# A change to a kernel

A Trainium2 kernel in raw Bass. Each change is traced through the code before it is run; then its result is given, and at the end why.

## The inputs

The reference program's inputs, by name, type and shape:

~~~text
x: float32 [32, 128, 128]
itok_B_0_8: int32 [32]
fside_Bx8_0: float32 [32, 8]
condB_sharedgateprob: float32 [32]
L0_cond_W1: float32 [10, 128, 32]
L0_cond_b1: float32 [10, 32]
L0_cond_W2: float32 [10, 32, 128]
L0_cond_b2: float32 [10, 128]
L0_cond_gamma: float32 [10, 128]
L0_cond_beta: float32 [10, 128]
L0_attn_W_in: float32 [4, 512, 128]
L0_attn_conv_w: float32 [4, 256, 4]
L0_attn_conv_b: float32 [4, 256]
L0_attn_W_x: float32 [4, 40, 256]
L0_attn_W_dt: float32 [4, 256, 8]
L0_attn_b_dt: float32 [4, 256]
L0_attn_A_log: float32 [4, 256, 16]
L0_attn_Dp: float32 [4, 256]
L0_attn_W_out: float32 [4, 128, 256]
L0_attn_ln_w: float32 [4, 128]
L0_attn_ln_b: float32 [4, 128]
L0_cond2_Wg: float32 [8, 128, 512]
L0_cond2_Wu: float32 [8, 128, 512]
L0_cond2_Wd: float32 [8, 512, 128]
L0_cond2_Sg: float32 [128, 512]
L0_cond2_Su: float32 [128, 512]
L0_cond2_Sd: float32 [512, 128]
L0_ffn_wg: float32 [128, 8]
L0_ffn_w_gate: float32 [8, 128, 512]
L0_ffn_w_down: float32 [8, 512, 128]
~~~

## The kernel

This version passes the check below. Parts that the changes do not touch are left out, as marked.

~~~python
import concourse.bass as bass
from concourse import mybir
from contextlib import ExitStack
NSEQ, T, D = 32, 128, 128
NL, DI, NS, NTAP = 4, 256, 16, 4
DTR = 8
NX = 2 * NS + DTR
G = 4
NG = NSEQ // G
TOK = G * T
NH = DI // 128
NIT = NL * NG
ADP, NLANG = 32, 10
NE, F, NF = 8, 512, 4
NE1 = NE + 1
CAP = 2 * NSEQ * T // NE
NSLOT = NE * CAP
# ... lines 18 to 24 stand in the diff
CLEAD = 2
# ... lines 26 to 34 stand in the diff
ALU, ACT, AX = mybir.AluOpType, mybir.ActivationFunctionType, mybir.AxisListType
ds = bass.ds
def setup_phase(nc, A, K, M):
    ctx = ExitStack()
    with ctx:
        def sb(name, shape, dt=f32):
            return ctx.enter_context(nc.sbuf_tensor(name, shape, dt))
        def sem(name):
            return ctx.enter_context(nc.semaphore(name))
        NAB = 4
        ids = sb("ids", [1, NSEQ], i32)
        xg = [sb(f"xg{p}", [128, G, D]) for p in range(NAB)]
        w12 = [sb(f"ad_w12{p}", [128, G, ADP + D + 1]) for p in range(NAB)]
        gb = [sb(f"ad_gb{p}", [128, G, 2, D]) for p in range(NAB)]
        xT = sb("ad_xT", [128, TOK])
        hT = sb("ad_hT", [64, TOK])
        y = sb("ad_y", [128, G, D])
        nrm = sb("ad_nrm", [128, G, D])
        stats = sb("ad_stats", [128, G, 6])
        mv = sb("ad_mv", [128, G, 2])
        vare = sb("ad_vare", [128, G])
        rstd = sb("ad_rstd", [128, G])
        spare = sb("ad_spare", [128, 1])
        wraw = sb("wraw", [128, NL, DI])
        cwb = sb("cwb", [128, NL * NTAP * DI])
        psT = ctx.enter_context(nc.psum_tensor("ad_psT", [128, 512], f32))
        psH = ctx.enter_context(nc.psum_tensor("ad_psH", [128, 512], f32))
        psA = ctx.enter_context(nc.psum_tensor("ad_psA", [128, 512], f32))
        ids_ld, raw_ld, w_ld, moe_ld, ad_ld = sem("ids_ld"), sem("raw_ld"), sem("w_ld"), sem("moe_ld"), [sem(f"ad_ld{p}") for p in range(NAB)]
        cst, tapped, xTd, xTc, hTd, hTc, summed = (sem(n) for n in ("cst", "tapped", "xTd", "xTc", "hTd", "hTc", "summed"))
        ysum, stat, var_ok, rstd_ok, normed, placed, pch, a_ok = (
            sem(n) for n in ("ysum", "stat", "var_ok", "rstd_ok", "normed", "placed", "pch", "a_ok"))
        NAD = 1 + 2 * G
        with nc.Block() as block:
            @block.sync
            def _(sp):
                sp.dma_start(ids[:, :], A["ids"]).then_inc(ids_ld, 16)
                sp.wait_ge(ids_ld, 16)
                sp.sem_inc(placed, CR)
                def load(j, p):
                    g = NAB * j + p
                    sp.wait_ge(placed, CR + g + 1 - NAB)
                    sp.dma_start(xg[p][:, :, :], A["x"][ds(g * G, G), :, :].rearrange("b t d -> t b d")).then_inc(ad_ld[p], 16)
                    for q in range(G):
                        lid = sp.value_load(ids[0:1, ds(g * G + q, 1)], min_val=0, max_val=NLANG - 1)
                        one = ds(lid, 1)
                        sp.dma_start(w12[p][:, q, :], A["W12"][one, :, :].rearrange("o h a -> (o h) a")).then_inc(ad_ld[p], 16)
                        sp.dma_start(gb[p][:, q, :, :], A["gb"][one, :, :].broadcast_to([128, 2, D])).then_inc(ad_ld[p], 16)
# ... lines 83 to 90 left out
            def _(act):
                act.dma_start(wraw[:, :, :], A["W_inT"][:, :, 0:DI].rearrange("l m d -> m l d")).then_inc(raw_ld, 16)
                act.dma_start(cwb[:, :], A["conv_wT"].rearrange("l k d -> (l k d)").unsqueeze(0).broadcast_to([128, NL * NTAP * DI])).then_inc(raw_ld, 16)
# ... lines 94 to 99 left out
                act.dma_start(K["wbc"][:, 0:NE, :], A["gateT"].rearrange("e b -> (e b)").unsqueeze(0).broadcast_to([128, NE * NSEQ]).rearrange("p (e b) -> p e b", e=NE)).then_inc(moe_ld, 16)
                act.dma_start(K["sgp"][:, :], A["sgate"].broadcast_to([128, NSEQ])).then_inc(moe_ld, 16)
# ... lines 102 to 121 left out
            def _(pool):
# ... lines 123 to 129 left out
                link(pool.memset(K["ident"][:, :], 0.0))
                link(pool.affine_select(out=K["ident"][:, :], in_=K["ident"][:, :], compare_op=ALU.not_equal, fill=1.0,
# ... lines 132 to 137 left out
                for q in range(3):
                    link(pool.affine_select(out=M["sel"][:, :, :], in_=M["sel"][:, :, :], compare_op=ALU.not_equal, fill=1.0,
                                            base=-32 * q, pattern=[[-1, 2 * NS], [0, 128]], channel_multiplier=1))
                pool.wait_ge(raw_ld, 32)
                for l in range(NL):
                    for k in range(NTAP):
                        pool.tensor_tensor(M["taps"][:, l, k, :], wraw[:, l, :], cwb[:, (l * NTAP + k) * DI:(l * NTAP + k + 1) * DI], ALU.mult)
                with pool.Fori(0, NG) as g:
                    pool.wait_ge(stat, CR + g + 1)
                    pool.tensor_tensor(vare[:, :], mv[:, :, 1], K["eps"][:, :], ALU.add).then_inc(var_ok, 1)
# ... lines 148 to 150 left out
            def _(pe):
# ... lines 152 to 155 left out
                def adapter(j, p):
# ... lines 157 to 159 left out
                    for q in range(G):
                        ins = pe.transpose(psT[:, q * T:(q + 1) * T], xg[p][:, q, :], K["ident"][:, :])
# ... lines 162 to 176 left out
            def _(dve):
# ... lines 178 to 181 left out
                dve.tensor_scalar(M["negA"][:, :, :], M["negA"][:, :, :], -1.0, None, ALU.mult)
                dve.wait_ge(moe_ld, 16 * 3)
                dve.tensor_scalar(K["wbc"][:, NE, :], K["sgp"][:, :], -1.0, 1.0, ALU.mult, ALU.add).then_inc(a_ok, 1)
                dve.wait_ge(a_ok, 2)
                dve.tensor_tensor(K["wbc"][:, 0:NE, :], K["wbc"][:, 0:NE, :], K["wbc"][:, NE, :].unsqueeze(1).broadcast_to([128, NE, NSEQ]), ALU.mult).then_inc(a_ok, 1)
                dve.wait_ge(a_ok, 3)
                dve.tensor_copy(K["wbc"][:, NE, :], K["sgp"][:, :])
                def adapter(j, p):
                    g = NAB * j + p
                    dve.wait_ge(summed, CR + g + 1)
                    dve.tensor_tensor(y[:, :, :], xg[p][:, :, :], psA[:, :].rearrange("p (q d) -> p q d", q=G), ALU.add).then_inc(ysum, 1)
# ... lines 193 to 196 left out
                    dve.wait_ge(normed, CR + 2 * g + 1)
                    dve.memset(spare[:, :], 0.0)
                    for q in range(G):
                        ins = dve.bn_aggr(mv[:, q, :], stats[:, q, :])
                    ins.then_inc(stat, 1)
                    dve.wait_ge(stat, CR + g + 1)
                    for q in range(G):
                        ins = dve.scalar_tensor_tensor(out=nrm[:, q, :], in0=y[:, q, :], scalar=mv[:, q, 0:1], in1=gb[p][:, q, 0, :], op0=ALU.subtract, op1=ALU.mult)
                    ins.then_inc(normed, 1)
                    dve.wait_ge(normed, CR + 2 * g + 2)
                    dve.wait_ge(rstd_ok, CR + g + 1)
                    for q in range(G):
                        ins = dve.scalar_tensor_tensor(out=K["h_res"][:, ds(g * G + q, 1), :].rearrange("p o d -> p (o d)"), in0=nrm[:, q, :], scalar=rstd[:, q:q + 1], in1=gb[p][:, q, 1, :], op0=ALU.mult, op1=ALU.add)
                    ins.then_inc(placed, 1)
                with dve.Fori(0, NG // NAB) as j:
                    for p in range(NAB):
                        adapter(j, p)
def mamba_phase(nc, A, K, M):
    ctx = ExitStack()
    with ctx:
        def sb(name, shape, dt=f32):
            return ctx.enter_context(nc.sbuf_tensor(name, shape, dt))
        def sem(name):
            return ctx.enter_context(nc.semaphore(name))
        taps, wz, wx, wdt, wo, par, negA, sel, xnT = (M[n] for n in ("taps", "wz", "wx", "wdt", "wo", "par", "negA", "sel", "xnT"))
        h_res, ident = K["h_res"], K["ident"]
        wcur = sb("wcur", [128, NTAP + 1, DI])
        wxcur = sb("wxcur", [128, NH, NX])
        wdcur = sb("wdcur", [64, DI])
        parc = sb("parc", [128, 8])
        Acur = [sb(f"Acur{p}", [128, NH * NS]) for p in range(2)]
        stats = sb("stats", [128, G, 6])
        mv = sb("mv", [128, G, 2])
        vare = sb("vare", [128, G])
        rstd = sb("rstd", [128, G])
        spare = sb("spare", [128, 1])
        xc = sb("xc", [128, G, D])
        u = sb("u", [128, NH, TOK])
        sz = [sb(f"sz{p}", [128, NH, TOK]) for p in range(2)]
        dt = [sb(f"dt{p}", [128, NH, G, T]) for p in range(2)]
        dtu = [sb(f"dtu{p}", [128, NH, TOK]) for p in range(2)]
        diag = sb("diag", [128, NH, 128])
        bc3 = [sb(f"bc3{p}", [96, TOK], bf16) for p in range(2)]
        xd = sb("xd", [64, TOK])
        mid = sb("mid", [32, TOK], bf16)
        r1 = sb("r1", [32, TOK])
# ... lines 243 to 254 stand in the diff
                                    "par_ok hi_ok mid_ok mids_ok r1_ok lo_ok exp_ok abs_ok ln_ok dt_ok dtu_ok diag_ok silu_ok ygated zeroed").split())
        def loop(eng, body, first, last):
            first()
            body(0, 0, False, True)
            with eng.Fori(0, (NIT - 2) // 2) as j:
                body(2 * j + 1, 1, True, True)
                body(2 * j + 2, 0, True, True)
            body(NIT - 1, 1, True, False)
            last()
        def use(b, c):
            if isinstance(b, int) and b == NIT - 1:
                c -= OUTP
            if isinstance(b, int) and b <= 0:
                return CR + 1 + (WUSE - 1) * (b + 1) + c - (c > OUTP)
            return CR + WUSE * b + WUSE - 1 + c
        def at_least(eng, sm, v):
            if not (isinstance(v, int) and v <= CR):
                eng.wait_ge(sm, v)
        with nc.Block() as block:
            @block.sync
            def _(sp):
                def weights(i):
                    lay = ds(i // NG, 1)
                    sp.dma_start(wcur[:, 0:NTAP, :], taps[:, lay, :, :].rearrange("p o k d -> p (o k) d")).then_inc(wcur_ld, 16)
                    sp.dma_start(wcur[:, NTAP:NTAP + 1, :], wz[:, lay, :]).then_inc(wcur_ld, 16)
                    sp.dma_start(wxcur[:, :, :], wx[:, ds(i // NG * NH, NH), :]).then_inc(wcur_ld, 16)
                    sp.dma_start(wdcur[32:32 + DTR, :], wdt[32:32 + DTR, lay, :].rearrange("p o d -> p (o d)")).then_inc(wcur_ld, 16)
                weights(0)
                for i in (1, 2):
                    sp.wait_ge(wready, use(i - 2, WUSE - 1))
                    weights(i)
                with sp.Fori(3, NIT) as i:
                    sp.wait_ge(wready, use(i - 2, WUSE - 1))
                    weights(i)
            @block.tensor
            def _(pe):
                for sm in (wready, brep, crep, red, skipped):
                    pe.sem_inc(sm, CR)
                def work(b, c):
                    at_least(pe, wfree, use(b, c))
                def broadcast_B(n, p, k):
                    at_least(pe, dbu, CR + n - 1)
                    pe.matmul(psB[k % 2][:, :], lhsT=sel[:, k, :], rhs=bc3[p][:, :], start=True, stop=True).then_inc(brep, 1)
                def broadcast_C(n, p, k):
                    at_least(pe, ccp, CR + n)
                    pe.matmul(psC[:, :], lhsT=sel[:, NS + k, :], rhs=bc3[p][:, :], start=True, stop=True).then_inc(crep, 1)
                def sum_states(n, p, k):
                    if k + 1 in PAIRED:
                        return
                    if k in PAIRED:
                        pe.wait_ge(paired, CR + (n - k) // NS * len(PAIRED) + PAIRED.index(k) + 1)
# ... lines 306 to 318 stand in the diff
                    if isinstance(b, int):
                        pe.wait_ge(wfree, use(b, OUTP) - 1)
                    else:
                        work(b, OUTP)
                    for q in range(G):
                        for c in range(NH):
                            ins = pe.matmul(psW[:, q * T:(q + 1) * T], lhsT=yg[:, c, q * T:(q + 1) * T],
                                            rhs=wo[:, ds((b - 1) // NG * NH + c, 1), :].rearrange("p o m -> p (o m)"), start=(c == 0), stop=(c == NH - 1))
                    ins.then_inc(wready, 1)
                def transposes(t):
                    pe.wait_ge(centred, CR + t + 1)
                    work(t - 2, 8)
                    for q in range(G):
                        ins = pe.transpose(psW[:, q * T:(q + 1) * T], xc[:, q, :], ident[:, :])
                    ins.then_inc(wready, 1)
                def pre(t, what):
                    b, c = t - 1, int(what[-1] == "1")
                    if what in ("x0", "more_x0", "x1", "more_x1"):
                        if what == "x0":
                            pe.wait_ge(wcur_ld, 64 * (t + 1))
                        if what[0] == "x":
                            work(b, c)
                        half = 0 if what[0] == "x" else NTAP // 2
                        for k in range(half, half + NTAP // 2):
                            ins = pe.matmul(psW[:, :], lhsT=wcur[:, k, c * 128:(c + 1) * 128], rhs=xnT[:, :, k:k + T], start=(k == 0), stop=(k == NTAP - 1))
                        if what[0] == "m":
                            ins.then_inc(wready, 1)
                    if what in ("z0", "z1"):
                        work(b, 2 + c)
                        pe.matmul(psW[:, :], lhsT=wcur[:, NTAP, c * 128:(c + 1) * 128], rhs=xnT[:, :, NTAP - 1:NTAP - 1 + T], start=True, stop=True).then_inc(wready, 1)
                    if what == "bcdt":
                        work(b, 5)
                        pe.wait_ge(silu_ok, CR + t + 1)
                        for c in range(NH):
                            ins = pe.matmul(psW[0:NX, :], lhsT=wxcur[:, c, :], rhs=u[:, c, :], start=(c == 0), stop=(c == NH - 1))
                        ins.then_inc(wready, 1)
                    if what in ("dt0", "dt1"):
                        work(b, 6 + c)
                        pe.matmul(psW[:, :], lhsT=wdcur[32:32 + DTR, c * 128:(c + 1) * 128], rhs=xd[32:32 + DTR, :], start=True, stop=True).then_inc(wready, 1)
                def parts(t):
                    pe.wait_ge(lo_ok, CR + t + 1)
                    pe.wait_ge(mids_ok, CR + t + 1)
                def first():
                    transposes(0)
                    for k in sorted(PE_AT):
# ... lines 364 to 370 stand in the diff
                        broadcast_C(k, 0, k)
                def body(i, p, prev, more):
                    for k in range(NS):
                        n = NS * i + k
                        if k < NS - 1:
# ... lines 376 to 392 stand in the diff
                            broadcast_C(n + CLEAD, p, k + CLEAD)
                        elif more:
                            if k + CLEAD == NS:
                                parts(i + 1)
                            broadcast_C(n + CLEAD, 1 - p, k + CLEAD - NS)
                def last():
                    for k in range(NS - RLAG, NS):
                        sum_states(NS * (NIT - 1) + k, 1, k)
                    pe.wait_ge(ygated, CR + NIT)
                    pe.wait_ge(wfree, use(NIT - 1, OUTP + 1) - 1)
                    for q in range(G):
                        for c in range(NH):
                            ins = pe.matmul(psW[:, q * T:(q + 1) * T], lhsT=yg[:, c, q * T:(q + 1) * T], rhs=wo[:, (NL - 1) * NH + c, :], start=(c == 0), stop=(c == NH - 1))
                    ins.then_inc(wready, 1)
                loop(pe, body, first, last)
            @block.scalar
            def _(act):
                for sm in (par_ok, hi_ok, mids_ok, exp_ok, ln_ok, da, ccp, wfree, silu_ok):
                    act.sem_inc(sm, CR)
                def pre(t, what, p):
                    b, c = t - 1, int(what[-1] == "1")
                    if what == "params":
                        lay = ds(t // NG, 1)
                        at_least(act, diag_ok, CR + t)
                        act.activation(parc[:, :], par[:, lay, :].rearrange("p o v -> p (o v)"), ACT.Copy)
                        act.activation(Acur[p][:, :], negA[:, lay, :].rearrange("p o v -> p (o v)"), ACT.Copy).then_inc(par_ok, 1)
                        act.wait_ge(par_ok, CR + t + 1)
                    if what == "norm":
                        act.wait_ge(wready, use(t - 2, 8) + 1)
                        act.activation(xnT[:, :, NTAP - 1:NTAP - 1 + T], psW[:, :].rearrange("p (q t) -> p q t", q=G), ACT.Identity,
                                       scale=parc[:, 0:1], bias=parc[:, 1:2]).then_inc(wfree, 1)
                    if what in ("x0", "x1"):
                        act.wait_ge(wready, use(b, c) + 1)
                        if c == 0:
                            at_least(act, skipped, CR + t)
                            at_least(act, dtu_ok, CR + t)
                        act.activation(u[:, c, :], psW[:, :], ACT.Identity, bias=parc[:, 2 + c:3 + c]).then_inc(wfree, 1)
                    if what in ("z0", "z1"):
                        act.wait_ge(wready, use(b, 2 + c) + 1)
                        at_least(act, ygated, CR + t - 1)
                        act.activation(sz[p][:, c, :], psW[:, :], ACT.Copy).then_inc(wfree, 1)
                    if what == "silu":
                        act.wait_ge(wfree, use(b, 4))
                        act.activation(u[:, :, :], u[:, :, :], ACT.Silu).then_inc(silu_ok, 1)
                        act.activation(sz[p][:, :, :], sz[p][:, :, :], ACT.Silu)
                        act.preload_act_table_set(LNEXP)
# ... lines 439 to 443 left out
                        act.activation(bc3[p][0:32, :], xd[0:32, :], ACT.Copy).then_inc(hi_ok, 1)
                    if what in ("dt0", "dt1"):
                        act.wait_ge(wready, use(b, 6 + c) + 1)
                        at_least(act, dbu, CR + NS * (t - 1))
                        act.activation(dtu[p][:, c, :], psW[:, :], ACT.Identity, bias=parc[:, 4 + c:5 + c]).then_inc(wfree, 1)
                    if what == "mid":
                        act.wait_ge(mid_ok, CR + t + 1)
                        act.activation(bc3[p][32:64, :], mid[:, :], ACT.Copy).then_inc(mids_ok, 1)
                    if what == "softplus":
                        flat = dt[p][:, :, :, :].rearrange("p c q t -> p (c q t)")
                        act.wait_ge(abs_ok, CR + t + 1)
                        act.activation(flat, flat, ACT.Exp).then_inc(exp_ok, 1)
                        act.wait_ge(exp_ok, CR + t + 1)
                        act.activation(flat, flat, ACT.Ln, bias=1.0).then_inc(ln_ok, 1)
                def copy_C(i, k):
                    n = NS * i + k
                    act.wait_ge(crep, CR + n + 1)
                    at_least(act, prod, CR + n + 1 - NCS)
                    act.activation(crs[k % NCS][:, :], psC[:, :], ACT.Copy).then_inc(ccp, 1)
                def decay(i, p, k):
                    n = NS * i + k
                    if k == 0:
                        act.wait_ge(dt_ok, CR + i + 1)
                    at_least(act, scan, CR + n + 1 - NDA)
                    for c in range(NH):
                        ins = act.activation(dA[k % NDA][:, c, :, 1:T], dt[p][:, c, :, 1:T], ACT.Exp, scale=Acur[p][:, c * NS + k:c * NS + k + 1])
                    ins.then_inc(da, 1)
                def first():
                    for k in range(NS):
                        for what in ACT_AT.get(k, ()):
                            pre(0, what, 0)
                def body(i, p, prev, more):
                    for k in range(NS):
                        copy_C(i, k)
                        if more:
                            for what in ACT_AT.get(k, ()):
                                pre(i + 1, what, 1 - p)
                        decay(i, p, k)
                loop(act, body, first, lambda: None)
            @block.vector
            def _(dve):
                for sm in (lo_ok, mid_ok, dbu, scan, stat, moments, centred, abs_ok, dt_ok, dtu_ok, ygated, diag_ok):
                    dve.sem_inc(sm, CR)
                for b in range(NDA):
                    ins = dve.memset(dA[b][:, :, :, 0:1], 0.0)
                ins.then_inc(zeroed, 1)
# ... lines 490 to 503 stand in the diff
                        at_least(dve, wfree, use(t - 2, 0))
                        for q in range(G):
                            ins = dve.bn_stats(stats[:, q, :], h_res[:, ds(g * G + q, 1), :].rearrange("p o d -> p (o d)"))
                        ins.then_inc(stat, 1)
                        dve.wait_ge(stat, CR + t + 1)
                        at_least(dve, centred, CR + t)
                        dve.memset(spare[:, :], 0.0)
                        for q in range(G):
                            ins = dve.bn_aggr(mv[:, q, :], stats[:, q, :])
                        ins.then_inc(moments, 1)
                    if what == "centre":
                        dve.wait_ge(rstd_ok, CR + t + 1)
                        at_least(dve, wready, use(t - 3, 8) + 1)
                        for q in range(G):
                            ins = dve.tensor_scalar(xc[:, q, :], h_res[:, ds(g * G + q, 1), :].rearrange("p o d -> p (o d)"), mv[:, q, 0:1], rstd[:, q:q + 1], ALU.subtract, ALU.mult)
                        ins.then_inc(centred, 1)
                    if what == "diag":
                        dve.wait_ge(silu_ok, CR + t + 1)
                        at_least(dve, skipped, CR + t)
                        for c in range(NH):
                            ins = dve.tensor_scalar(diag[:, c, :], ident[:, :], parc[:, 6 + c:7 + c], None, ALU.mult)
                        ins.then_inc(diag_ok, 1)
                    if what == "lo":
                        dve.wait_ge(r1_ok, CR + t + 1)
                        at_least(dve, mids_ok, CR + t)
                        dve.tensor_copy(mid[:, :], r1[:, :]).then_inc(mid_ok, 1)
                        dve.wait_ge(mid_ok, CR + t + 1)
                        dve.tensor_tensor(bc3[p][64:96, :], r1[:, :], mid[:, :], ALU.subtract).then_inc(lo_ok, 1)
                    vflat = dtu[p][:, :, :].rearrange("p c t -> p (c t)")
                    dflat = dt[p][:, :, :, :].rearrange("p c q t -> p (c q t)")
                    if what == "abs":
                        dve.wait_ge(wfree, use(t - 1, 8))
                        at_least(dve, da, CR + NS * (t - 1))
                        dve.scalar_tensor_tensor(out=dflat, in0=vflat, scalar=-1.0, in1=vflat, op0=ALU.mult, op1=ALU.min).then_inc(abs_ok, 1)
                    if what == "dt":
                        dve.wait_ge(ln_ok, CR + t + 1)
                        dve.scalar_tensor_tensor(out=dflat, in0=vflat, scalar=0.0, in1=dflat, op0=ALU.max, op1=ALU.add).then_inc(dt_ok, 1)
                        dve.wait_ge(dt_ok, CR + t + 1)
                        dve.tensor_tensor(vflat, dflat, u[:, :, :].rearrange("p c t -> p (c t)"), ALU.mult).then_inc(dtu_ok, 1)
                def gate(i, p):
# ... lines 544 to 550 stand in the diff
                    at = ds((b - 1) % NG * G, G)
                    dve.tensor_tensor(h_res[:, at, :], h_res[:, at, :], psW[:, :].rearrange("p (q d) -> p q d", q=G), ALU.add).then_inc(wfree, 1)
                def first():
                    for t in range(2):
                        for what in ("moments", "centre"):
# ... lines 556 to 563 stand in the diff
                        for what in DVE_AT.get(k, ()):
                            if what == "gate" and prev:
                                gate(i - 1, 1 - p)
                            if what == "residual" and prev:
                                residual(i)
                            if more and what in ("moments", "centre"):
# ... lines 570 to 584 stand in the diff
                    at = slice((NG - 1) * G, NG * G)
                    dve.tensor_tensor(h_res[:, at, :], h_res[:, at, :], psW[:, :].rearrange("p (q d) -> p q d", q=G), ALU.add)
                loop(dve, body, first, last)
            @block.gpsimd
            def _(pool):
                for sm in (prod, paired, rstd_ok, r1_ok):
                    pool.sem_inc(sm, CR)
                def pre(t, what, p):
                    if what == "rstd":
                        pool.wait_ge(moments, CR + t + 1)
                        pool.tensor_tensor(vare[:, :], mv[:, :, 1], K["eps"][:, :], ALU.add).then_inc(var_ok, 1)
                        pool.wait_ge(var_ok, t + 1)
                        at_least(pool, centred, CR + t)
                        pool.tensor_tensor(rstd[:, :], vare[:, :], K["nhalf"][:, :], ALU.pow).then_inc(rstd_ok, 1)
                    if what == "r1":
                        at_least(pool, lo_ok, CR + t)
                        pool.wait_ge(hi_ok, CR + t + 1)
                        pool.tensor_tensor(r1[:, :], xd[0:32, :], bc3[p][0:32, :], ALU.subtract).then_inc(r1_ok, 1)
                def first():
                    pre(0, "rstd", 0)
                    pre(1, "rstd", 1)
                    pre(0, "r1", 0)
                def body(i, p, prev, more):
                    for k in range(NS):
                        n = NS * i + k
                        if more and k == RSTD_AT:
                            pre(i + 2, "rstd", p)
                        if more and k == R1_AT:
                            pre(i + 1, "r1", 1 - p)
                        pool.wait_ge(scan, CR + n + 1)
                        pool.wait_ge(ccp, CR + n + 1)
                        at_least(pool, red, CR + n + 1 - NGB)
                        pool.tensor_tensor(gg[k % NGB][:, :, :], hh[k % NHB][:, :, :], crs[k % NCS][:, :].unsqueeze(1).broadcast_to([128, NH, TOK]), ALU.mult).then_inc(prod, 1)
                        if k in PAIRED:
                            pool.wait_ge(prod, CR + n + 1)
                            pool.tensor_tensor(gg[k % NGB][:, :, :], gg[k % NGB][:, :, :], gg[(k - 1) % NGB][:, :, :], ALU.add).then_inc(paired, 1)
                loop(pool, body, first, lambda: None)
def dense_phase(nc, A, K, x1_sb):
    ctx = ExitStack()
    with ctx:
        def sb(name, shape, dt=f32):
            return ctx.enter_context(nc.sbuf_tensor(name, shape, dt))
        def sem(name):
            return ctx.enter_context(nc.semaphore("d_" + name))
        NST = NE1 * NF
        NXW, NSG, NAC = 3, 3, 3
        DLAG = 2
        wgu, wbc, h_res, ident = K["wgu"], K["wbc"], K["h_res"], K["ident"]
# ... lines 633 to 637 left out
        sg = [sb(f"sg{b}", [128, TOK]) for b in range(NSG)]
        ac = [sb(f"ac{b}", [128, TOK]) for b in range(NAC)]
        cT = sb("cT", [128, TOK])
        zrow = sb("zrow", [128, NSLOT * D // 128 // 8])
        bank = [ctx.enter_context(nc.psum_tensor(f"d_bank{b}", [128, 512], f32)) for b in range(8)]
        psG, psU, psD, psT, psM = bank[0:2], bank[2:4], bank[4], bank[5], bank[6:8]
# ... lines 644 to 649 left out
        def at_least(eng, sm, v):
            if not (isinstance(v, int) and v <= CR):
                eng.wait_ge(sm, v)
# ... lines 653 to 660 left out
        with nc.Block() as block:
# ... lines 662 to 679 left out
            def _(pool):
                pool.sem_inc(scaled, CR)
                pool.memset(zrow[:, :], 0.0).then_inc(zero, 1)
                def body(g, p):
                    for e in range(NE1):
# ... lines 685 to 688 left out
                        pool.tensor_tensor(xw[(NE1 * p + e) % NXW][:, :, :], x1T[p][:, :, :],
                                           wbc[:, e, ds(G * g, G)].unsqueeze(2).broadcast_to([128, G, T]), ALU.mult).then_inc(scaled, 1)
# ... lines 691 to 696 left out
            def _(pe):
                for sm in (trans, gated, upped, summed, logits, tokens):
                    pe.sem_inc(sm, CR)
                def transpose_x(g):
                    pe.wait_ge(x1_ok, CR + g + 1)
                    at_least(pe, xT_ok, CR + g)
                    for q in range(G):
                        ins = pe.transpose(psT[:, q * T:(q + 1) * T], x1g[:, q, :], ident[:, :])
# ... lines 705 to 714 left out
                def post(g):
# ... lines 716 to 721 left out
                    for q in range(G):
                        ins = pe.transpose(psM[1][:, q * T:(q + 1) * T], cT[:, q * T:(q + 1) * T], ident[:, :])
                    ins.then_inc(tokens, 1)
                def body(g, p, prev, more):
                    for r in range(NST):
# ... lines 727 to 738 left out
                        if more and r == 12:
                            transpose_x(g + 1)
                        if prev and r == DLAG + 1:
# ... lines 742 to 749 left out
            def _(act):
# ... lines 751 to 759 left out
                def body(g, p, prev, more):
                    for r in range(NST):
                        n = NST * g + r
                        if prev and r == 8:
# ... lines 764 to 767 left out
                        if more and r == 14:
# ... lines 769 to 774 left out
            def _(dve):
                for sm in (x1_ok, acted, log_ok):
                    dve.sem_inc(sm, CR)
                def residual(g, p):
                    at_least(dve, trans, CR + g)
                    dve.wait_ge(x_ld[p], 16 * (g // 2 + 1) if isinstance(g, int) else 8 * (g - p + 2))
                    dve.tensor_tensor(x1g[:, :, :], xin[p][:, :, :], h_res[:, ds(g * G, G), :], ALU.add)
                    dve.tensor_tensor(x1_sb[:, ds(g * G, G), :], xin[p][:, :, :], h_res[:, ds(g * G, G), :], ALU.add).then_inc(x1_ok, 1)
# ... lines 783 to 785 left out
                def body(g, p, prev, more):
                    for r in range(NST):
                        n = NST * g + r
                        if more and r == 4:
                            residual(g + 1, 1 - p)
                        if prev and r == 8:
# ... lines 792 to 795 left out
                        dve.tensor_tensor(ac[r % NAC][:, :], sg[r % NSG][:, :], psU[r % 2][:, :], ALU.mult).then_inc(acted, 1)
                loop(dve, lambda: residual(0, 0), body, logits_out)
def router_phase(nc, A, K):
    ctx = ExitStack()
    with ctx:
        def sb(name, shape, dt=f32):
            return ctx.enter_context(nc.sbuf_tensor(name, shape, dt))
# ... lines 803 to 812 left out
        psP = ctx.enter_context(nc.psum_tensor("r_psP", [128, 512], f32))
        psS = ctx.enter_context(nc.psum_tensor("r_psS", [128, 512], f32))
        made, chain, expd, masked, counted, slots, pch = (ctx.enter_context(nc.semaphore("r_" + n)) for n in "made chain expd masked counted slots pch".split())
        def over_e(v):
            return v[:, :].unsqueeze(2).broadcast_to(all_e)
        def over_t(v):
            return v[:, :].unsqueeze(1).broadcast_to(all_e)
        with nc.Block() as block:
# ... lines 821 to 854 left out
            def _(dve):
# ... lines 856 to 865 left out
                def first_of(m, vals, best):
                    tt(tmp[:, :, :], vals, over_e(best), ALU.is_equal)
                    tt(score[:, :, :], tmp[:, :, :], over_t(rank), ALU.mult)
                    reduced(keep[:, :], score[:, :, :], ALU.max)
                    tt(m, score[:, :, :], over_e(keep), ALU.is_equal)
                def place(c, m):
                    dve.wait_ge(counted, 2 * c + 1)
                    link(dve.tensor_copy(tot[:, :, :].rearrange("p b e -> p (b e)"), psS[:, 0:NSEQ * NE]))
                    for e in range(NE):
                        start = 0.0 if c == 0 else s2[:, e:e + 1]
                        ins = dve.tensor_tensor_scan(out=cum[:, :, e], data0=one_t[:, :], data1=tot[:, :, e], initial=start, op0=ALU.mult, op1=ALU.add)
# ... lines 877 to 880 left out
                    dve.tensor_tensor(pos[:, :, :], pos[:, :, :], psP[:, 0:NSEQ * NE].rearrange("p (b e) -> p b e", e=NE), ALU.add).then_inc(counted, 1)
                    dve.wait_ge(counted, 2 * c + 2)
                    tt(tmp[:, :, :], pos[:, :, :], m[:, :, :], ALU.mult)
                    reduced(s1[:, :], tmp[:, :, :], ALU.add)
                    tt(tmp[:, :, :], m[:, :, :], over_t(base), ALU.mult)
                    reduced(b1[:, :], tmp[:, :, :], ALU.add)
                    link(dve.tensor_scalar(kept[c][:, :], s1[:, :], float(CAP), None, ALU.is_lt))
                    link(dve.scalar_tensor_tensor(out=b1[:, :], in0=s1[:, :], scalar=float(CAP - 1), in1=b1[:, :], op0=ALU.min, op1=ALU.add))
                    link(dve.tensor_scalar(b2[:, :], kept[c][:, :], -FAR, FAR, ALU.mult, ALU.add))
                    tt(b2[:, :], b1[:, :], b2[:, :], ALU.add)
# ... lines 891 to 897 left out
                reduced(den[:, :], gates[:, :, :], ALU.add)
                link(dve.reciprocal(den[:, :], den[:, :]))
                tt(gates[:, :, :], gates[:, :, :], over_e(den), ALU.mult)
                reduced(mx[:, :], gates[:, :, :], ALU.max)
                first_of(m1[:, :, :], gates[:, :, :], mx)
                link(dve.tensor_scalar(l2[:, :, :], m1[:, :, :], -3.0e38, None, ALU.mult))
                dve.tensor_tensor(l2[:, :, :], l2[:, :, :], lg[:, :, :], ALU.add).then_inc(masked, 1)
# ... lines 905 to 908 left out
                tt(tmp[:, :, :], gates[:, :, :], m1[:, :, :], ALU.mult)
                reduced(g1[:, :], tmp[:, :, :], ALU.add)
                dve.tensor_tensor(tmp[:, :, :], gates[:, :, :], m2[:, :, :], ALU.mult).then_inc(masked, 1)
                dve.wait_ge(masked, 3)
                reduced(g2[:, :], tmp[:, :, :], ALU.add)
                tt(den[:, :], g1[:, :], g2[:, :], ALU.add)
                link(dve.tensor_scalar(den[:, :], den[:, :], 1e-9, None, ALU.max))
                link(dve.reciprocal(den[:, :], den[:, :]))
                tt(g1[:, :], g1[:, :], den[:, :], ALU.mult)
                tt(g2[:, :], g2[:, :], den[:, :], ALU.mult)
                place(1, m2)
                for c, (g, w) in enumerate(((g1, K["w1"]), (g2, K["w2"]))):
                    link(dve.tensor_tensor(w[:, :], g[:, :], kept[c][:, :], ALU.mult))
def sparse_phase(nc, A, K, x1_sb, out):
    ctx = ExitStack()
    with ctx:
        def sb(name, shape, dt=f32):
            return ctx.enter_context(nc.sbuf_tensor(name, shape, dt))
        def sem(name):
            return ctx.enter_context(nc.semaphore("e_" + name))
# ... lines 929 to 939 left out
        bank = [ctx.enter_context(nc.psum_tensor(f"e_bank{b}", [128, 512], f32)) for b in range(8)]
        psT, psH, psE = bank[0:2], bank[2:6], bank[6:8]
# ... lines 942 to 947 left out
        def at_least(eng, sm, v):
            if not (isinstance(v, int) and v <= CR):
                eng.wait_ge(sm, v)
# ... lines 951 to 954 left out
        with nc.Block() as block:
# ... lines 956 to 995 left out
            def _(pe):
                for sm in (trans, upped, downed):
                    pe.sem_inc(sm, CR)
                def up(e, p, j, c):
# ... lines 1000 to 1004 left out
                    for q in range(4):
                        ins = pe.transpose(psT[c][:, q * 128:(q + 1) * 128], dx[p][:, 4 * c + q, :], K["ident"][:, :])
# ... lines 1007 to 1037 left out
            def _(dve):
# ... lines 1039 to 1052 left out
                for b in range(NSEQ):
                    dve.wait_ge(gat[b % NO], 32 * (b // NO + 1))
                    dve.scalar_tensor_tensor(out=part[b % NO][:, :], in0=got[0][b % NO][:, :], scalar=K["w1"][:, b:b + 1], in1=x1_sb[:, b, :], op0=ALU.mult, op1=ALU.add).then_inc(partd, 1)
# ... lines 1056 to 1058 left out
                    dve.scalar_tensor_tensor(out=fin[b % NO][:, :], in0=got[1][b % NO][:, :], scalar=K["w2"][:, b:b + 1], in1=part[b % NO][:, :], op0=ALU.mult, op1=ALU.add).then_inc(find, 1)
def mega(nc, A, out):
    ctx = ExitStack()
    with ctx:
        def sb(c, name, shape, dt=f32):
            return c.enter_context(nc.sbuf_tensor(name, shape, dt))
        K = {
            "h_res": sb(ctx, "h_res", [128, NSEQ, D]),
            "ident": sb(ctx, "ident", [128, 128]),
            "eps": sb(ctx, "eps", [128, G]),
            "nhalf": sb(ctx, "nhalf", [128, G]),
            "wgu": sb(ctx, "wgu", [128, NE1, 2, F]),
            "scattered": ctx.enter_context(nc.semaphore("scattered")),
            "wgu_ld": ctx.enter_context(nc.semaphore("wgu_ld")),
            "wbc": sb(ctx, "wbc", [128, NE1, NSEQ]),
            "sgp": sb(ctx, "sgp", [128, NSEQ]),
            "wr": sb(ctx, "wr", [128, NE]),
        }
        with ExitStack() as c2:
            M = {
                "taps": sb(c2, "taps", [128, NL, NTAP, DI]),
                "wz": sb(c2, "wz", [128, NL, DI]),
                "wx": sb(c2, "wx", [128, NL * NH, NX]),
                "wdt": sb(c2, "wdt", [64, NL, DI]),
                "wo": sb(c2, "wo", [128, NL * NH, D]),
                "par": sb(c2, "par", [128, NL, 8]),
                "negA": sb(c2, "negA", [128, NL, NH * NS]),
                "sel": sb(c2, "sel", [96, 2 * NS, 128], bf16),
# ... lines 1087 to 1100 left out
def kernel(**inputs):
# ... lines 1102 to 1104 left out
    I = {k: np.asarray(v) for k, v in inputs.items()}
    c = np.ascontiguousarray
    def halves(a):
        return a.reshape(NL, NH, 128).transpose(2, 0, 1)
# ... lines 1109 to 1114 left out
    arrays = {
# ... lines 1116 to 1120 left out
        "A_log": I["L0_attn_A_log"].reshape(NL, NH, 128, NS).transpose(2, 0, 1, 3).reshape(128, NL, NH * NS),
# ... lines 1122 to 1134 left out
~~~

## The check

Each version is built for the chip and then run in the instruction-level simulator with its race detector on. The run must end, and the outputs must be finite and agree with the reference within bounds. A version can fail by a data race, a semaphore race, a deadlock, NaN or inf, wrong values, a read of memory that it has not written, or a refusal by the build. The simulator fills memory that was never written with NaN and refuses most reads of bytes that still belong to an earlier tile. The race detector takes semaphore waits and drains, with what follows from them, as order. Queue order serves between TensorE's matmuls and transposes, except in the row-tile case below; on another engine it does not order a compute instruction's write after an earlier compute instruction's read, whatever the distance. It also counts as data races, when nothing orders them, two engines on one PSUM bank and 32-partition quadrant, reads included; two matmuls from different row tiles of one tiling mode into one bank and quadrant; and two Pool instructions in which different Q7 cores both read or both write the same 16 partitions, the cores being counted from each operand's start partition. A wait on an engine's compute instruction covers its earlier compute instructions. Most reads of SBUF or PSUM bytes last written under another tensor's name are refused, padding included.

## Change 1, to the kernel above

~~~diff
--- before.py
+++ after.py
@@ -18,7 +18,7 @@
 NCH = CAP // 128
 EPS = 1e-5
 CR = 8
-NDA, NDB, NHB, NGB, NCS = 4, 2, 2, 4, 4
+NDA, NHB, NGB, NCS = 4, 3, 4, 4
 RLAG = 3
 WUSE = 9
 OUTP = 4
@@ -26,9 +26,9 @@
 PE_AT = {1: ["x0"], 2: ["more_x0"], 3: ["x1"], 4: ["more_x1"], 5: ["z0"], 6: ["z1"], 9: ["bcdt"], 10: ["dt0"], 11: ["dt1"]}
 ACT_AT = {1: ["params", "norm"], 4: ["x0"], 5: ["x1"], 6: ["z0"], 7: ["z1"], 9: ["silu"], 11: ["bcdt"], 12: ["dt0"], 13: ["dt1"], 14: ["mid"],
           15: ["softplus"]}
-DVE_AT = {4: ["gate"], 9: ["residual", "moments"], 10: ["diag"], 12: ["lo"], 13: ["abs"], 14: ["centre"], 15: ["dt"]}
+DVE_AT = {3: ["gate"], 9: ["residual", "moments"], 10: ["diag"], 12: ["lo"], 13: ["abs"], 14: ["centre"], 15: ["dt"]}
 PAIRED = (2, 15)
-OUT_AT, SKIP_AT, TR_AT, RSTD_AT, R1_AT = 7, 12, 15, 12, 11
+OUT_AT, SKIP_AT, TR_AT, RSTD_AT, R1_AT = 7, 3, 15, 12, 11
 LNEXP = "natural_log_exp_and_others"
 FAR = 65536.0
 f32, bf16, i32, u32 = mybir.dt.float32, mybir.dt.bfloat16, mybir.dt.int32, mybir.dt.uint32
@@ -243,12 +243,12 @@
         yg = sb("yg", [128, NH, TOK])
         crs = [sb(f"crs{b}", [128, TOK]) for b in range(NCS)]
         dA = [sb(f"dA{b}", [128, NH, G, T]) for b in range(NDA)]
-        dB = [sb(f"dB{b}", [128, NH, TOK]) for b in range(NDB)]
         hh = [sb(f"hh{b}", [128, NH, TOK]) for b in range(NHB)]
         gg = [sb(f"gg{b}", [128, NH, TOK]) for b in range(NGB)]
-        bank = [ctx.enter_context(nc.psum_tensor(f"bank{b}", [128, 512], f32)) for b in range(8)]
+        dB = ctx.enter_context(nc.psum_tensor("psdB", [128, NH, TOK], f32))
+        bank = [ctx.enter_context(nc.psum_tensor(f"bank{b}", [128, 512], f32)) for b in range(6)]
         psB, psC, psW = bank[0:2], bank[2], bank[3]
-        psY = [bank[4:6], bank[6:8]]
+        psY = bank[4:6]
         (wcur_ld, wready, wfree, brep, crep, dbu, da, scan, ccp, prod, paired, red, stat, moments, var_ok, rstd_ok, centred, skipped,
          par_ok, hi_ok, mid_ok, mids_ok, r1_ok, lo_ok, exp_ok, abs_ok, ln_ok, dt_ok, dtu_ok, diag_ok, silu_ok, ygated, zeroed) = (
             sem("m_" + n) for n in ("wcur_ld wready wfree brep crep dbu da scan ccp prod paired red stat moments var_ok rstd_ok centred skipped "
@@ -306,13 +306,13 @@
                     else:
                         pe.wait_ge(prod, CR + n + 1)
                     for c in range(NH):
-                        ins = pe.matmul(psY[p][c][:, :], lhsT=ident[:, :], rhs=gg[k % NGB][:, c, :], start=False, stop=(k == NS - 1))
+                        ins = pe.matmul(psY[c][:, :], lhsT=ident[:, :], rhs=gg[k % NGB][:, c, :], start=False, stop=(k == NS - 1))
                     ins.then_inc(red, 2 if k in PAIRED else 1)
                 def skip(t, p):
                     pe.wait_ge(diag_ok, CR + t + 1)
-                    at_least(pe, ygated, CR + t - 1)
+                    at_least(pe, ygated, CR + t)
                     for c in range(NH):
-                        ins = pe.matmul(psY[p][c][:, :], lhsT=diag[:, c, :], rhs=u[:, c, :], start=True, stop=False)
+                        ins = pe.matmul(psY[c][:, :], lhsT=diag[:, c, :], rhs=u[:, c, :], start=True, stop=False)
                     ins.then_inc(skipped, 1)
                 def out_projection(b):
                     pe.wait_ge(ygated, CR + b)
@@ -364,7 +364,6 @@
                         for what in PE_AT[k]:
                             pre(0, what)
                     transposes(1)
-                    skip(0, 0)
                     parts(0)
                     broadcast_B(0, 0, 0)
                     for k in range(CLEAD):
@@ -376,17 +375,17 @@
                             broadcast_B(n + 1, p, k + 1)
                         elif more:
                             broadcast_B(n + 1, 1 - p, 0)
+                        if k < RLAG and prev:
+                            sum_states(n - RLAG, 1 - p, NS + k - RLAG)
+                        if k == SKIP_AT:
+                            skip(i, p)
                         if k >= RLAG:
                             sum_states(n - RLAG, p, k - RLAG)
-                        elif prev:
-                            sum_states(n - RLAG, 1 - p, NS + k - RLAG)
                         if more:
                             for what in PE_AT.get(k, ()):
                                 pre(i + 1, what)
                         if prev and k == OUT_AT:
                             out_projection(i)
-                        if more and k == SKIP_AT:
-                            skip(i + 1, 1 - p)
                         if more and k == TR_AT:
                             transposes(i + 2)
                         if k + CLEAD < NS:
@@ -490,14 +489,14 @@
                 dve.wait_ge(zeroed, 1)
                 def input_term(n, p, k):
                     dve.wait_ge(brep, CR + n + 1)
-                    at_least(dve, scan, CR + n + 1 - NDB)
-                    dve.tensor_tensor(dB[k % NDB][:, :, :], dtu[p][:, :, :], psB[k % 2][:, :].unsqueeze(1).broadcast_to([128, NH, TOK]), ALU.mult).then_inc(dbu, 1)
+                    at_least(dve, scan, CR + n)
+                    dve.tensor_tensor(dB[:, :, :], dtu[p][:, :, :], psB[k % 2][:, :].unsqueeze(1).broadcast_to([128, NH, TOK]), ALU.mult).then_inc(dbu, 1)
                 def scan_step(n, p, k):
                     dve.wait_ge(da, CR + n + 1)
                     dve.wait_ge(dbu, CR + n + 1)
                     at_least(dve, prod, CR + n + 1 - NHB)
                     dve.tensor_tensor_scan(out=hh[k % NHB][:, :, :].rearrange("p c t -> p (c t)"), data0=dA[k % NDA][:, :, :, :].rearrange("p c q t -> p (c q t)"),
-                                           data1=dB[k % NDB][:, :, :].rearrange("p c t -> p (c t)"), initial=0.0, op0=ALU.mult, op1=ALU.add).then_inc(scan, 1)
+                                           data1=dB[:, :, :].rearrange("p c t -> p (c t)"), initial=0.0, op0=ALU.mult, op1=ALU.add).then_inc(scan, 1)
                 def pre(t, what, p):
                     g = t % NG
                     if what == "moments":
@@ -544,7 +543,7 @@
                     dve.wait_ge(red, CR + NS * (i + 1))
                     dve.wait_ge(wready, use(i, OUTP) + 1)
                     for c in range(NH):
-                        ins = dve.tensor_tensor(yg[:, c, :], sz[p][:, c, :], psY[p][c][:, :], ALU.mult)
+                        ins = dve.tensor_tensor(yg[:, c, :], sz[p][:, c, :], psY[c][:, :], ALU.mult)
                     ins.then_inc(ygated, 1)
                 def residual(b):
                     dve.wait_ge(wready, use(b, OUTP) + 1)
@@ -556,8 +555,6 @@
                             pre(t, what, t)
                     for what in ("diag", "lo", "abs", "dt"):
                         pre(0, what, 0)
-                    dve.wait_ge(dtu_ok, CR + 1)
-                    input_term(0, 0, 0)
                 def body(i, p, prev, more):
                     for k in range(NS):
                         n = NS * i + k
@@ -570,15 +567,10 @@
                                 pre(i + 2, what, p)
                             if more and what in ("abs", "lo", "diag", "dt"):
                                 pre(i + 1, what, 1 - p)
-                        if k < NS - 1:
-                            input_term(n + 1, p, k + 1)
-                            scan_step(n, p, k)
-                        elif more:
-                            scan_step(n, p, k)
-                            dve.wait_ge(dtu_ok, CR + i + 2)
-                            input_term(n + 1, 1 - p, 0)
-                        else:
-                            scan_step(n, p, k)
+                        if k == 0:
+                            dve.wait_ge(dtu_ok, CR + i + 1)
+                        input_term(n, p, k)
+                        scan_step(n, p, k)
                 def last():
                     gate(NIT - 1, 1)
                     dve.wait_ge(wready, use(NIT - 1, OUTP + 1) + 1)
~~~

### Trace

1. Diff, hunk by hunk.
- Constants: `NDB` is gone, `NHB` goes 2 to 3, and `NDA, NGB, NCS` stay 4.
- Schedule: gate moves from k=4 to k=3, and `SKIP_AT` from 12 to 3.
- Buffers: the SBUF `dB` pair becomes one PSUM tensor `psdB` [128, 2, 512] f32. `bank` shrinks to 6, and `psY` is one pair, `bank[4:6]`.
- PE: `sum_states` and `skip` use `psY[c]`, and `skip` waits `ygated` at CR+t instead of CR+t-1.
- PE first/body: `skip(0, 0)` leaves `first`. In the body the previous iteration's sums come first, then `skip(i, p)` at k=3, then this iteration's sums.
- DVE: `input_term` waits `scan` at CR+n, and scan reads the single `dB`. `gate` reads `psY[c]`.
- DVE first/body: the early `input_term(0,0,0)` goes. Each k runs `input_term` then `scan_step`, with a `dtu_ok` wait at k=0.

2. PSUM space and operands. `psdB` is 2*512*4 = 4096 bytes, two banks. With six banks of 2048 bytes this fills 16 KiB exactly. `input_term` reads SBUF `dtu` and PSUM `psB`, so it has one PSUM tensor input, and its write is fp32. The scan reads SBUF `dA` and PSUM `dB`, again one PSUM input. The Trainium skill's PSUM page permits 4-byte VectorE writes and one PSUM tensor input. SBUF loses 8 KiB of `dB` per partition and gains 4 KiB of `hh`. No fault here.

3. Single `dB`. Can input n+1 overwrite what scan n reads? `at_least(dve, scan, CR + n)` for n=1 asks CR+1, which is scan 0 complete. For n=0 the integer form skips the wait, and nothing has read it. For n=16 the value is CR+16, scan 15 complete. The read after write is covered by `dve.wait_ge(dbu, CR + n + 1)`. Only DVE touches those two banks. Closed.

4. `psB` reuse. `broadcast_B(n)` waits `dbu` at CR+n-1, so input n-2 has finished with bank n%2. At n=2 it asks CR+1, met by input 0. Input 0 now runs in body k=0 after `brep` CR+1, which `first` issued on PE. PE asks for CR+1 only at body k=1, so removing the early input creates no cycle.

5. Single `psY`. For i=1, PE at k=0, 1, 2 takes sums 13, 14 and 15. Sum 14 returns, and sum 15 adds 2 to `red`, reaching CR+16. DVE gate(0) at k=3 waits `red` CR+16 and then increments `ygated` to CR+1. `skip(1)` waits `ygated` CR+1 before its start=True matmul, so the bank read and the rewrite are ordered. Sum 16 follows skip on the same queue. For i=0, skip(0) needs only diag_ok CR+1 and precedes sum 0. Closed.

6. Does skip at k=3 deadlock? Before gate(0), DVE needs scan 18, hence `prod` CR+16, `da` CR+19 and `brep` CR+19. B18 goes out at PE k=1, and C18 at PE k=0. Product 17 waits red CR+14, given by sum 13 at PE k=0. Product 18 waits CR+15, given by sum 15 at PE k=2. None needs skip(1). ScalarE x0 at k=4 for t=2 waits skipped CR+2, which is skip(1) at PE k=3. PE's x1 at k=3 then waits for ScalarE's x0. ScalarE reaches it with C20, issued at PE k=2, and prod CR+17. The cycle suspicion finds no closing edge.

7. `u` and `diag`. ScalarE's x0 of t=i+1 waits skipped CR+i+1, so skip(i) has read `u`. DVE diag at k=10 for t=i+1 waits skipped at the same value, so `diag` is also free. `parc` is rewritten for t only after diag_ok CR+t. Closed.

8. `hh` with three slots. The write is `out=hh[k % NHB]` in `scan_step`, and the guard is `at_least(dve, prod, CR + n + 1 - NHB)`. Pool reads `hh[k % NHB]` after `scan` CR+n+1 and increments `prod`.
- n=3, k=3: slot 0, last reader product 0, guard CR+1. Right.
- n=15, k=15: slot 0, last reader product 12, guard CR+13. Right.
- n=16, k=0 of i=1: slot 0 again, because 16 is not a multiple of 3. The last reader is product 15, which requires CR+16. The guard gives CR+14, that is, products through 13.
- n=17: slot 1, reader 13, guard CR+15. Enough.
- n=18: slot 2, reader 14, guard CR+16. Enough.
Only the first step of each later iteration reuses the slot just written.

9. Does another wait before scan 16 imply product 15?
- `dtu_ok` CR+2 comes from DVE's own k=15 work, before scan 15.
- `brep` CR+17 is B16, issued at PE k=15 before sum 12, behind dbu CR+15. No product 15.
- `scan` CR+16 is what lets product 15 start, not what shows it finished.
- `dbu` CR+17 is DVE's own input 16.
- `da` CR+17: ScalarE copies C16 behind prod CR+13 and crep CR+17 (C16, issued at PE k=14), then decays behind scan CR+13 and dt_ok CR+2.
- PE sum 15, which would need `paired` of product 15, sits at body 1 k=2. The gate that waits for it is at DVE k=3, after scan 16.
No path orders product 15 before scan 16.

10. The collision: Pool's product 15 reads `hh[0]` from scan 15's completion onward, while DVE runs input 16 and then writes `hh[0]` in scan 16. Different engines, same bytes, no semaphore between them. It recurs at every iteration boundary, at n=32 and so on to n=496. If Pool is late, it reads state 16's values instead of state 15's. Wrong values are thus a possible companion, but the unordered pair exists on every schedule.

11. Forecast. Space, operand rules, the single `psY` and `dB`, and the moved skip all close. The modulo-3 index on k with a guard counted in n leaves product 15 and scan 16 unordered at the first iteration boundary. The detector should report a data race on `hh0`, ahead of any output comparison.

Verdict before the run: it fails with a data race (chance of passing: 3 in 100).

### Result

The version failed with a data race.

~~~text
RaceCondition: Single-core race (core 0)
WRITE(hh0) without proper synchronization with prior op READ(hh0) which is Pool instruction #72, but this WRITE is only synchronized with Pool instructions through #70.
Prior Instruction I-3581 :  PL TensorTensor wait:S[m_red]>=20 out=[dt.float32@gg3_set:[[1024, 128], [1, 1024]]] in=[dt.float32@hh0_set:[[1024, 128], [1, 1024]], dt.float32@crs3_set:[[512, 128], [0, 2], [1, 512]]] op=AluOpType.mult  update:S[m_prod]++1
Current Instruction I-2873 : DVE TensorScalarPtr wait:S[m_prod]>=R[DVE_tmp_2870] out=[dt.float32@hh0_set:[[1024, 128], [1, 1024]]] in=[dt.float32@dA0_set:[[1024, 128], [1, 1024]], 0, dt.float32@psdB_set:[[1024, 128], [1, 1024]]] op0=AluOpType.mult reverse0=False op1=AluOpType.add reverse1=False apply_transpose=False is_tensor_scalar_addr=False is_scalar_tensor_tensor=True is_tensor_tensor_scan=True negate_second_output=False  update:S[m_scan]++1
~~~

## Trying a fix

Steps 8 to 10 found this: the DVE `WRITE(hh0)` is scan 16 at k=0, and Pool #72, reading `hh0` into `gg3`, is product 15. The write is ordered only through Pool #70. With `NHB` 4, dividing `NS` 16, the guard counts the slot's true last reader.

~~~diff
--- before.py
+++ after.py
@@ -19,5 +19,5 @@
 EPS = 1e-5
 CR = 8
-NDA, NHB, NGB, NCS = 4, 3, 4, 4
+NDA, NHB, NGB, NCS = 4, 4, 4, 4
 RLAG = 3
 WUSE = 9
~~~

Slot k % 4 equals n % 4 across iterations, so scan 16 takes `hh0` last read by product 12, and its guard asks CR+13. The fourth slot costs 4096 bytes per partition, giving 16 KiB for `hh`, equal to the two `dB` and two `hh` buffers of the passing kernel. The guard asks for no later product than before, so it adds no deadlock. What remains is a fault in the moved gate, skip or PSUM `dB` that the race hid. Chance of passing: 90 in 100.

The patched version passed the check.

The run confirms that, with four `hh` slots, no race shows at the iteration boundaries and nothing that the first one hid appears; it was not run on a chip. The patch cures the fault and adds no order. It gives up 4096 bytes per partition, so `hh` takes back the SBUF that `dB` freed. `NDA`, `NGB` and `NCS` already divide 16. The moved gate and skip passed together, neither tested alone.

## Why change 1 failed

The rule is arithmetic in the code: a guard of n + 1 - `NHB` names the last reader of `hh[k % NHB]` at every step only while `NHB` divides `NS`, since k restarts and n does not. In the passing kernel `NHB` was 2, so scan 16 took slot 0 from scan 14, and its guard CR+15 covered product 14. The Trainium skill's architecture overview calls unsynchronised concurrent access to the same memory a real hazard, so a chip could overwrite state 15 while Pool reads it (not run).

The trace in hindsight. Step 8 decided it, by running k through 15 into 0 with three slots and comparing the guard CR+14 with the needed CR+16. Step 9 excluded the indirect paths through `brep`, `da`, `dbu`, `dtu_ok` and `scan`, and step 10 named the pair that the message reports. The patched version keeps the single `psdB`, the single `psY` and the skip at k=3, so its pass supports the closings of steps 2 to 7 under this checker. The wrong values that step 10 called possible were not shown by the run.

To carry over. When the depth of a buffer rotation changes and the slot is indexed by an inner counter that restarts while the guard counts in a running total, check that the depth divides the inner trip count, or that the guard or another wait covers the slot's true last reader after the restart, and run the first reuse after the restart by hand.
